# A change to a kernel

A Trainium2 kernel in raw Bass for eight cores. Each change is traced through the code before it is run; then its result is given, and at the end why.

## The inputs

From the reference program:

~~~python
kernel_name = 'mk_decoder_preln_d4_seqx_r8_377e0e'
~~~

The reference program's inputs, by name, type and shape, before any split over the cores:

~~~text
x: float32 [2, 512, 128]
ctx_1024: float32 [2, 77, 128]
mask_BxSxS2_ik1: int32 [2, 512, 77]
mask_Bx1xSxS2_ik1: int32 [2, 1, 512, 77]
mask_BxS_bf1: bool [2, 512]
L0_attn_W: float32 [384, 128]
L0_attn_b: float32 [384]
L0_xattn_gamma: float32 [128]
L0_xattn_beta: float32 [128]
L0_ffn_w1: float32 [8, 128, 128]
L0_ffn_w2: float32 [8, 128, 128]
L0_ffn_w3: float32 [8, 128, 128]
L0_ffn_ws1: float32 [128, 32]
L0_ffn_ws2: float32 [128, 32]
L0_ffn_ws3: float32 [32, 128]
L0_ffn_wr: float32 [128, 8]
L1_attn_Wq: float32 [128, 128]
L1_attn_bq: float32 [128]
L1_attn_Wk: float32 [128, 128]
L1_attn_bk: float32 [128]
L1_attn_Wv: float32 [128, 128]
L1_attn_bv: float32 [128]
L1_attn_Wo: float32 [128, 128]
L1_attn_bo: float32 [128]
L1_attn_head_gates: float32 [16]
L1_attn_rel_bias: float32 [127, 16]
L1_xattn_Wq: float32 [128, 128]
L1_xattn_bq: float32 [128]
L1_xattn_Wk: float32 [128, 128]
L1_xattn_bk: float32 [128]
L1_xattn_Wv: float32 [128, 128]
L1_xattn_bv: float32 [128]
L1_xattn_Wo: float32 [128, 128]
L1_xattn_bo: float32 [128]
L1_ffn_W1: float32 [8, 128, 512]
L1_ffn_b1: float32 [8, 512]
L1_ffn_W2: float32 [8, 512, 128]
L1_ffn_b2: float32 [8, 128]
L1_ffn_Wg: float32 [128, 8]
L1_ffn_bg: float32 [8]
L2_attn_W_hg: float32 [256, 128]
L2_xattn_attn_norm_w: float32 [2, 128]
L2_xattn_Wq: float32 [2, 128, 1024]
L2_xattn_Wk: float32 [2, 128, 1024]
L2_xattn_Wv: float32 [2, 128, 1024]
L2_xattn_Wo: float32 [2, 1024, 128]
L2_xattn_bo: float32 [2, 128]
L2_xattn_cross_norm_w: float32 [2, 128]
L2_xattn_cWq: float32 [2, 128, 1024]
L2_xattn_cWk: float32 [2, 128, 1024]
L2_xattn_cWv: float32 [2, 128, 1024]
L2_xattn_cWo: float32 [2, 1024, 128]
L2_xattn_cbo: float32 [2, 128]
L2_xattn_ff_norm_w: float32 [2, 128]
L2_xattn_ff_w1: float32 [2, 128, 512]
L2_xattn_ff_b1: float32 [2, 512]
L2_xattn_ff_w2: float32 [2, 512, 128]
L2_xattn_ff_b2: float32 [2, 128]
L2_xattn_norm_out_w: float32 [128]
L2_xattn_proj_w: float32 [128, 128]
L2_xattn_proj_b: float32 [128]
L2_ffn_w1: float32 [512, 128]
L2_ffn_b1: float32 [512]
L2_ffn_w2: float32 [128, 512]
L2_ffn_b2: float32 [128]
L3_attn_Wd: float32 [128, 128]
L3_attn_bd: float32 [128]
L3_attn_Wb: float32 [128, 16]
L3_attn_bb: float32 [16]
L3_attn_Wc: float32 [128, 16]
L3_attn_bc: float32 [16]
L3_attn_Wo: float32 [128, 128]
L3_attn_bo: float32 [128]
L3_attn_A: float32 [128, 16]
L3_xattn_Wq: float32 [128, 128]
L3_xattn_bq: float32 [128]
L3_xattn_Wk: float32 [128, 128]
L3_xattn_bk: float32 [128]
L3_xattn_Wv: float32 [128, 128]
L3_xattn_bv: float32 [128]
L3_xattn_Wo: float32 [128, 128]
L3_xattn_bo: float32 [128]
L3_ffn_w_gate: float32 [8, 128]
L3_ffn_w_in: float32 [8, 512, 128]
L3_ffn_w_out: float32 [8, 128, 512]
~~~

## The kernel

This version passes the check below. Parts that the changes do not touch are left out, as marked.

~~~python
from contextlib import ExitStack
import numpy as np
import concourse.bass as bass
from concourse import mybir
F32 = mybir.dt.float32
F32R = mybir.dt.float32r
BF16 = mybir.dt.bfloat16
I32 = mybir.dt.int32
U8 = mybir.dt.uint8
ALU = mybir.AluOpType
ACT = mybir.ActivationFunctionType
AXX = mybir.AxisListType.X
P = 128
CORES, BATCHES = 8, 2
SHARE = CORES // BATCHES
B, T, C = 1, 512, 128
NT = B * T // P
TB = T // P
KC = 77
H = 16
# ... lines 21 to 28 left out
        self.sem = ctx.enter_context(nc.semaphore(name))
        self.base = 0
        self.count = 0
    def step(self):
        self.count += 1
        return 1
    def at(self, n):
        return self.base + n
# ... lines 37 to 40 left out
        self.sem = ctx.enter_context(nc.semaphore(name))
# ... lines 42 to 63 left out
        self.sig = {n: Signal(nc, ctx, n) for n in self.SIGNALS}
        self.bank = [ctx.enter_context(nc.psum_tensor(f"bank{i}", [P, BANK], F32)) for i in range(8)]
# ... lines 66 to 71 left out
        self.xn_t = sb("xn_t", [P, B * T])
# ... lines 73 to 80 left out
def normalise(core, src, ident, mean_free=True, weight=None, keep_rows=None, loads=(), tiles=TB, prefetch=None,
              also_pool=None):
    nc, sig = core.nc, core.sig
# ... lines 84 to 94 left out
    with nc.Block() as block:
# ... lines 96 to 100 left out
        def _(dve):
# ... lines 102 to 104 left out
            if mean_free:
                for t in range(tiles):
                    last = nc.vector.bn_stats(core.stats[:, t, :], src[:, t, :])
                link(dve, last)
                for t in range(tiles):
                    last = nc.vector.bn_aggr(core.mv[:, t, :], core.stats[:, t, :])
# ... lines 111 to 113 left out
            else:
                for t in range(tiles):
                    last = nc.vector.tensor_tensor_reduce(
# ... lines 117 to 170 left out
def project(core, jobs, rope=None, prefetch=None, zeros=(), spread=None):
    nc, sig = core.nc, core.sig
# ... lines 173 to 185 left out
    with nc.Block() as block:
# ... lines 187 to 208 left out
        def _(act):
            for i in by_act:
                dst, lhs, rhs, col, add, _ = plain[i]
# ... lines 212 to 218 left out
        def _(pool):
# ... lines 220 to 223 left out
            for n, i in enumerate(turned):
                dst = plain[i][0]
# ... lines 226 to 231 left out
        def _(dve):
# ... lines 233 to 249 left out
            def take(i):
                dst, lhs, rhs, col, add, _ = plain[i]
# ... lines 252 to 280 left out
def stacked_heads(core, ctx, xt, weights, biases, low_part, scale, q, k, v, gated=None, loads=(), also_pool=None):
    nc, sig = core.nc, core.sig
# ... lines 283 to 345 left out
def causal_attention(core, ctx, q_of, k_of, v_of, dst, ident, wo, causal, prefetch=None, e_room=None, v_bias=None):
    nc, sig = core.nc, core.sig
    units = [(h, qt) for h in range(H) for qt in range(TB)]
    U = len(units)
    JOINT = 4
    NS, NT2, NE, NTS = 4, 2, 6, 6
    LAG, AHEAD = 5, 1
# ... lines 353 to 355 left out
    e_sb = sb("e_sb", [P, NE, T])
    e_t = e_room[:, :NTS * TB * T].rearrange("p (s k q) -> p s k q", k=TB, q=T)
    o_t = core.xn_t
    room = core.xn[:].rearrange("p t c -> p (t c)")
    nmax, den, rden = (room[:, i * U:(i + 1) * U] for i in range(3))
    s_bank, t_bank, o_bank, y_bank = core.bank[0:4], core.bank[4:6], core.bank[6], core.bank[7]
    def value_step(p):
        return TB * JOINT * (p + 1) - 1 + LAG + 2
    value_at = {value_step(p) + k: (p, k) for p in range(groups) for k in range(TB)}
    take_at = {value_step(g) + 4: g for g in range(groups)}
    out_at = {value_step(g) + 7: g for g in range(groups)}
    add_at = {value_step(g) + 9: g for g in range(groups)}
    steps = max(add_at) + 2
    by_pool = [u for u in range(U) if units[u][1] < 2]
    by_dve = [u for u in range(U) if u not in by_pool]
    with nc.Block() as block:
# ... lines 372 to 376 left out
        def _(pe):
            def scores(u):
                h, qt = units[u]
                n = (qt + 1) * P
                if u >= NS:
                    pe.wait_ge(sig["exp_done"].sem, sig["exp_done"].at(u - NS + 1))
                out = s_bank[u % NS][:, :n]
                nc.tensor.matmul(out, q_of(h, qt), k_of(h)[:, :n], start=True, stop=False)
                nc.tensor.matmul(out[:, n - P:n], causal[0], causal[1], start=False, stop=True).then_inc(
                    sig["s_done"].sem, sig["s_done"].step())
            def turn(u):
                h, qt = units[u]
                divided, done = (by_pool, sig["kept"]) if u in by_pool else (by_dve, sig["norm_rows"])
                pe.wait_ge(done.sem, done.at(divided.index(u) + 1))
                if u >= NT2:
                    pe.wait_ge(sig["turn_taken"].sem, sig["turn_taken"].at(u - NT2 + 1))
                for k in range(qt + 1):
                    ins = nc.tensor.transpose(t_bank[u % NT2][:, k * P:(k + 1) * P],
                                              e_sb[:, u % NE, k * P:(k + 1) * P], ident)
                ins.then_inc(sig["turn_done"].sem, sig["turn_done"].step())
            def values(g, k):
                if k == 0:
                    pe.wait_ge(sig["turn_taken"].sem, sig["turn_taken"].at(TB * JOINT * (g + 1)))
                    if g >= 1:
                        pe.wait_ge(sig["o_done"].sem, sig["o_done"].at(g))
                for h in range(JOINT * g, JOINT * (g + 1)):
                    row = (h * 32) % P
                    ins = nc.tensor.matmul(o_bank[row:row + 32, k * P:], v_of(h, k), e_t[:, h % NTS, k, k * P:],
                                           start=k == 0, stop=k == TB - 1)
                if k == TB - 1:
                    ins.then_inc(sig["pv_done"].sem, sig["pv_done"].step())
            def out(g):
                pe.wait_ge(sig["o_done"].sem, sig["o_done"].at(g + 1))
                if g >= 1:
                    pe.wait_ge(sig["out_added"].sem, sig["out_added"].at(g))
                for qt in range(TB):
                    ins = nc.tensor.matmul(y_bank[:, qt * C:(qt + 1) * C], o_t[:, qt * P:(qt + 1) * P], wo(g),
                                           start=True, stop=True)
                ins.then_inc(sig["out_done"].sem, sig["out_done"].step())
# ... lines 416 to 432 left out
        def _(dve):
            link = core.dve_chain.link
            def maxima(u):
                h, qt = units[u]
                dve.wait_ge(sig["s_done"].sem, sig["s_done"].at(u + 1))
                nc.vector.tensor_reduce(nmax[:, u:u + 1], s_bank[u % NS][:, :(qt + 1) * P], AXX, ALU.max,
                                        negate=True).then_inc(sig["max_done"].sem, sig["max_done"].step())
            def divide(u):
                h, qt = units[u]
                dve.wait_ge(sig["exp_done"].sem, sig["exp_done"].at(u + 1))
                ins = nc.vector.reciprocal(rden[:, u:u + 1], den[:, u:u + 1])
                if u in by_pool:
                    ins.then_inc(sig["sum_turned"].sem, sig["sum_turned"].step())
                    return
                link(dve, ins)
                e = e_sb[:, u % NE, :(qt + 1) * P]
                nc.vector.tensor_scalar(e, e, rden[:, u:u + 1], None, ALU.mult).then_inc(
                    sig["norm_rows"].sem, sig["norm_rows"].step())
            def add(g):
                dve.wait_ge(sig["out_done"].sem, sig["out_done"].at(g + 1))
                if g >= 1:
                    dve.wait_ge(sig["out_added"].sem, sig["out_added"].at(g))
                rows = dst[:].rearrange("p t c -> p (t c)")
                nc.vector.tensor_tensor(rows, rows, y_bank[:], ALU.add).then_inc(
                    sig["out_added"].sem, sig["out_added"].step())
# ... lines 458 to 465 left out
        def _(act):
            def exps(u):
                h, qt = units[u]
                n = (qt + 1) * P
                act.wait_ge(sig["max_done"].sem, sig["max_done"].at(u + 1))
                if u >= NE:
                    act.wait_ge(sig["turn_done"].sem, sig["turn_done"].at(u - NE + 1))
                nc.scalar.activation(e_sb[:, u % NE, :n], s_bank[u % NS][:, :n], ACT.Exp, bias=nmax[:, u:u + 1],
                                     accum_out=den[:, u:u + 1]).then_inc(sig["exp_done"].sem, sig["exp_done"].step())
            def copy(u):
                h, qt = units[u]
                n = qt + 1
                act.wait_ge(sig["turn_done"].sem, sig["turn_done"].at(u + 1))
                if h >= NTS:
                    act.wait_ge(sig["pv_done"].sem, sig["pv_done"].at((h - NTS) // JOINT + 1))
                nc.scalar.activation(e_t[:, h % NTS, 0:n, qt * P:(qt + 1) * P],
                                     t_bank[u % NT2][:, :n * P].rearrange("p (k q) -> p k q", q=P), ACT.Copy).then_inc(
                    sig["turn_taken"].sem, sig["turn_taken"].step())
            def take(g):
                act.wait_ge(sig["pv_done"].sem, sig["pv_done"].at(g + 1))
                if g >= 1:
                    act.wait_ge(sig["out_done"].sem, sig["out_done"].at(g))
                nc.scalar.activation(o_t[:], o_bank[:], ACT.Identity, bias=v_bias[:, g:g + 1]).then_inc(
                    sig["o_done"].sem, sig["o_done"].step())
# ... lines 490 to 497 left out
def top_attention(core, ctx, q, k, v, bias, dst, ident, flip, barred, need, wo, bo, v_bias, prefetch=None):
    nc, sig = core.nc, core.sig
    units = [(g, qt, j) for g in range(H // 4) for qt in range(TB) for j in range(4)]
    U, BATCH, NB = len(units), 4, len(units) // 4
    NS, NW, NL, NET = 4, 10, 12, 8
    LATE = 7
    def sb(name, shape, dt=F32):
        return ctx.enter_context(nc.sbuf_tensor(f"{name}_{nc.next_id()}", shape, dt))
    s_sb, work, e_t = sb("t_s", [P, NW, T]), sb("t_work", [P, 2, T]), sb("t_et", [P, NET, TB, P])
# ... lines 507 to 512 left out
    o_t = core.xn_t
    s_bank, t_bank, o_bank, y_bank = core.bank[0:4], core.bank[4:6], core.bank[6], core.bank[7]
    STEPS = U + LATE + 6
    with nc.Block() as block:
# ... lines 517 to 521 left out
        def _(pe):
            def place_bias(u):
                g, qt, j = units[u]
                if u >= NS:
                    pe.wait_ge(sig["counted"].sem, sig["counted"].at(u - NS + 1))
                nc.tensor.matmul(s_bank[u % NS][:], flip, bias(4 * g + j, qt), start=True, stop=False)
            def scores(u):
                g, qt, j = units[u]
                rows = slice(32 * j, 32 * j + 32)
                nc.tensor.matmul(s_bank[u % NS][:], q[rows, g, qt * P:(qt + 1) * P], k[rows, g, :], start=False,
                                 stop=True).then_inc(sig["s_done"].sem, sig["s_done"].step())
# ... lines 533 to 540 left out
            def turn(u):
# ... lines 542 to 552 left out
            def values(b, c):
                g, qt = divmod(b, TB)
                if c == 0:
# ... lines 556 to 558 left out
                    if qt == 0 and g >= 1:
                        pe.wait_ge(sig["o_done"].sem, sig["o_done"].at(g))
# ... lines 561 to 564 left out
                if c == TB - 1:
                    ins.then_inc(sig["pv_done"].sem, sig["pv_done"].step())
            def turn_out(g):
                pe.wait_ge(sig["o_done"].sem, sig["o_done"].at(g + 1))
# ... lines 569 to 572 left out
                ins.then_inc(sig["out_done"].sem, sig["out_done"].step())
            place_bias(0)
            scores(0)
            for i in range(STEPS):
                if 0 <= i - 2 < U:
                    bar_second(i - 2)
                if i + 1 < U:
                    place_bias(i + 1)
                    scores(i + 1)
                b, c = divmod(i - LATE - 4, BATCH)
                if 0 <= b < NB:
                    values(b, c)
                if i < U:
                    bar_first(i)
                if 0 <= i - LATE < U:
                    turn(i - LATE)
                g, late = divmod(i - LATE - 4 - 16, 16)
                if late == 1 and 0 <= g < H // 4 - 1:
                    turn_out(g)
            turn_out(H // 4 - 1)
            pe.wait_ge(sig["sum_turned"].sem, sig["sum_turned"].at(H // 4))
# ... lines 594 to 597 left out
            for qt in range(TB):
                y = s_bank[0][:, qt * C:(qt + 1) * C]
                nc.tensor.matmul(y, o_t[:, qt * P:(qt + 1) * P], wo, start=True, stop=False)
                ins = nc.tensor.matmul(y, core.ones_row[0:1, :], bo, start=False, stop=True)
            ins.then_inc(sig["y_done"].sem, sig["y_done"].step())
        @block.vector
        def _(dve):
            link, mark = core.dve_chain.link, core.dve_chain.mark
            listed = {}
            def first(u):
                dve.wait_ge(sig["s_taken"].sem, sig["s_taken"].at(u + 1))
# ... lines 609 to 612 left out
            def second(u):
                dve.wait_ge(sig["first_barred"].sem, sig["first_barred"].at(u + 1))
                nc.vector.max(best[:, u % NL, 8:16], s_bank[u % NS][:]).then_inc(
                    sig["second_done"].sem, sig["second_done"].step())
            def third(u):
                dve.wait_ge(sig["second_barred"].sem, sig["second_barred"].at(u + 1))
                link(dve, nc.vector.max(best[:, u % NL, 16:24], s_bank[u % NS][:]))
                nc.vector.match_replace(work[:, u % 2, :], best[:, u % NL, 16:24], s_bank[u % NS][:], -3.0e38).then_inc(
# ... lines 621 to 639 left out
            def divide(g):
                heads = y_bank[:].rearrange("p (t j d) -> p t j d", t=TB, j=4)
                dve.wait_ge(sig["out_done"].sem, sig["out_done"].at(g + 1))
                link(dve, nc.vector.reciprocal(rden[:], heads[:, :, :, 8]))
                nc.vector.tensor_tensor(o_q[:, :, 32 * g:32 * g + 32].rearrange("p t (j d) -> p t j d", j=4),
                                        heads[:, :, :, 0:8], wide(rden[:], 8, 3), ALU.mult).then_inc(
                    sig["sum_turned"].sem, sig["sum_turned"].step())
            for i in range(STEPS):
# ... lines 648 to 658 left out
                if late == 2 and 0 <= g < H // 4 - 1:
                    divide(g)
            divide(H // 4 - 1)
            dve.wait_ge(sig["y_done"].sem, sig["y_done"].at(1))
            rows = dst[:].rearrange("p t c -> p (t c)")
            nc.vector.tensor_tensor(rows, rows, s_bank[0][:], ALU.add)
        @block.gpsimd
        def _(pool):
            def mask_first(u):
                pool.wait_ge(sig["s_taken"].sem, sig["s_taken"].at(u + 1))
# ... lines 669 to 690 left out
        def _(act):
            def take_scores(u):
# ... lines 693 to 695 left out
                nc.scalar.activation(s_sb[:, u % NW, :], s_bank[u % NS][:], ACT.Copy).then_inc(
                    sig["s_taken"].sem, sig["s_taken"].step())
            def number(u):
                act.wait_ge(sig["third_done"].sem, sig["third_done"].at(u + 1))
                nc.scalar.activation(unread[:], s_bank[u % NS][:], ACT.Relu, scale=-(2.0 ** -100),
# ... lines 701 to 707 left out
                nc.scalar.activation(low_mask[:, u % 2, :], s, ACT.Relu, bias=least[:, u % NL:u % NL + 1],
                                     scale=-1.0).then_inc(sig["low_masked"].sem, sig["low_masked"].step())
                act.wait_ge(sig["low_masked"].sem, sig["low_masked"].at(u + 1))
                nc.scalar.activation(s, s, ACT.Identity, bias=best[:, u % NL, 0:1], scale=-1.0).then_inc(
                    sig["shifted"].sem, sig["shifted"].step())
            def exps(u):
                act.wait_ge(sig["turn_done"].sem, sig["turn_done"].at(u + 1))
                if u >= NET:
                    act.wait_ge(sig["pv_done"].sem, sig["pv_done"].at(u // BATCH - 1))
                nc.scalar.activation(e_t[:, u % NET].rearrange("p c q -> p (c q)"), t_bank[u % 2][:], ACT.Exp,
                                     scale=-1.0).then_inc(sig["exp_done"].sem, sig["exp_done"].step())
            def take(g):
                act.wait_ge(sig["pv_done"].sem, sig["pv_done"].at(TB * (g + 1)))
                if g >= 1:
                    act.wait_ge(sig["out_done"].sem, sig["out_done"].at(g))
                nc.scalar.activation(o_sb[:], o_bank[:], ACT.Copy).then_inc(sig["o_done"].sem, sig["o_done"].step())
            take_scores(0)
            for i in range(STEPS):
                if 0 <= i - 3 < U:
                    number(i - 3)
                if 0 <= i - LATE - 1 < U:
                    exps(i - LATE - 1)
                if 0 <= i - LATE < U:
                    prepare(i - LATE)
                if i + 1 < U:
                    take_scores(i + 1)
                g, late = divmod(i - LATE - 4 - 16, 16)
                if late == 0 and 0 <= g < H // 4 - 1:
                    take(g)
            take(H // 4 - 1)
            act.wait_ge(sig["raw_ready"].sem, sig["raw_ready"].at(1))
            nc.scalar.activation(o_t[:], o_bank[:], ACT.Identity, bias=v_bias).then_inc(
                sig["act_done"].sem, sig["act_done"].step())
    core.end_region()
def paired_self_attention(core, ctx, q, k, v, scale, key_add, dst, ident, wo, bo, loads=()):
# ... lines 743 to 767 stand in the diff
            def scores(u):
                p, qt, _ = units[u]
                if u >= NS:
                    pe.wait_ge(sig["s_taken"].sem, sig["s_taken"].at(u + 1 - NS + 1))
                for h in range(2):
                    nc.tensor.matmul(s_bank[(u + h) % NS][:], q[rows(h), p, qt * P:(qt + 1) * P], k[rows(h), p, :],
                                     start=True, stop=True).then_inc(sig["s_done"].sem, sig["s_done"].step())
            def turn(u):
                pe.wait_ge(sig["norm_rows"].sem, sig["norm_rows"].at(u + 1))
                if u >= NT2:
                    pe.wait_ge(sig["turn_taken"].sem, sig["turn_taken"].at(u - NT2 + 1))
                for c in range(TB):
                    ins = nc.tensor.transpose(t_bank[u % NT2][:, c * P:(c + 1) * P],
                                              e_sb[:, u % NE, c * P:(c + 1) * P], ident)
                ins.then_inc(sig["turn_done"].sem, sig["turn_done"].step())
            def values(p, c):
                if c == 0:
                    pe.wait_ge(sig["turn_taken"].sem, sig["turn_taken"].at(PER * (p + 1)))
                    if p >= 1:
                        pe.wait_ge(sig["o_done"].sem, sig["o_done"].at(p))
                for h in range(2):
                    at = (2 * p + h) * 64
                    ins = nc.tensor.matmul(o_bank[rows(h), :], v[:, c, at:at + 64], e_t[:, (2 * p + h) % NTS, c, :],
# ... lines 791 to 818 stand in the diff
                e = e_sb[:, u % NE, :]
                pool.wait_ge(sig["sum_turned"].sem, sig["sum_turned"].at(u + 1))
                nc.gpsimd.tensor_scalar(e, e, rden[:, u:u + 1], 1.0, ALU.mult, ALU.mult).then_inc(
                    sig["norm_rows"].sem, sig["norm_rows"].step())
        @block.vector
        def _(dve):
            def maxima(u):
                dve.wait_ge(sig["s_done"].sem, sig["s_done"].at(u + 1))
                if u >= NE:
                    dve.wait_ge(sig["turn_done"].sem, sig["turn_done"].at(u - NE + 1))
                nc.vector.tensor_tensor_reduce(out=e_sb[:, u % NE, :], in0=s_bank[u % NS][:], in1=key_add, scale=-scale,
                                               scalar=3.0e38, op0=ALU.add, op1=ALU.min,
                                               accum_out=least[:, u:u + 1]).then_inc(
                    sig["s_taken"].sem, sig["s_taken"].step())
            def divide(u):
# ... lines 834 to 853 stand in the diff
                act.wait_ge(sig["s_taken"].sem, sig["s_taken"].at(u + 1))
                e = e_sb[:, u % NE, :]
                nc.scalar.activation(e, e, ACT.Exp, bias=least[:, u:u + 1], scale=-1.0,
                                     accum_out=den[:, u:u + 1]).then_inc(sig["exp_done"].sem, sig["exp_done"].step())
            def copy(u):
                p, qt, h = units[u]
                act.wait_ge(sig["turn_done"].sem, sig["turn_done"].at(u + 1))
                if p >= 2:
                    act.wait_ge(sig["pv_done"].sem, sig["pv_done"].at(p - 1))
                nc.scalar.activation(e_t[:, (2 * p + h) % NTS, :, qt * P:(qt + 1) * P],
                                     t_bank[u % NT2][:].rearrange("p (k q) -> p k q", q=P), ACT.Copy).then_inc(
                    sig["turn_taken"].sem, sig["turn_taken"].step())
            def take(p):
                act.wait_ge(sig["pv_done"].sem, sig["pv_done"].at(p + 1))
# ... lines 868 to 880 stand in the diff
    def sb(name, shape, dt=F32):
        return ctx.enter_context(nc.sbuf_tensor(f"{name}_{nc.next_id()}", shape, dt))
    s_bank = core.bank[0]
    t_bank = (core.bank[4], core.bank[7])
    o_bank = core.bank[5]
    e_sb = sb("ce_sb", [P, G, KC])
    s_sb = sb("cs_sb", [P, G, KC])
    e_t = sb("ce_t", [P, G, P])
    mx = sb("cmx", [P, G])
    den = sb("cden", [P, G])
    rden = sb("crden", [P, G])
    o_sb = sb("co_sb", [P, G * C])
    NQ = G // 4
    NU = len(units)
    with nc.Block() as block:
        @block.sync
        def _(sp):
            prefetch(sp)
        @block.tensor
        def _(pe):
            def scores(u):
                if u >= 1:
                    pe.wait_ge(sig["s_taken"].sem, sig["s_taken"].at(u))
                for g in range(G):
                    ins = nc.tensor.matmul(s_bank[:, g * KC:(g + 1) * KC],
                                           q_of(units[u], g), k_of(units[u], g), start=True, stop=True)
                ins.then_inc(sig["s_done"].sem, sig["s_done"].step())
            def turns(u):
                pe.wait_ge(sig["exp_done"].sem, sig["exp_done"].at(u + 1))
                for j in range(NQ):
                    n = NQ * u + j
                    if n >= 2:
                        pe.wait_ge(sig["turn_taken"].sem, sig["turn_taken"].at(n - 1))
                    for g in range(4 * j, 4 * j + 4):
                        ins = nc.tensor.transpose(t_bank[n % 2][:KC, (g % 4) * P:(g % 4 + 1) * P],
                                                  e_sb[:, g, :], ident)
                    ins.then_inc(sig["turn_done"].sem, sig["turn_done"].step())
            def values(u):
                if u >= 1:
                    pe.wait_ge(sig["o_done"].sem, sig["o_done"].at(u))
                pe.wait_ge(sig["turn_taken"].sem, sig["turn_taken"].at(NQ * (u + 1)))
                for g in range(G):
                    ins = nc.tensor.matmul(o_bank[:, g * C:(g + 1) * C], e_t[:KC, g, :],
                                           v_of(units[u], g), start=True, stop=True)
                ins.then_inc(sig["pv_done"].sem, sig["pv_done"].step())
            scores(0)
            for u in range(NU):
                if u + 1 < NU:
                    scores(u + 1)
                turns(u)
                values(u)
        @block.vector
        def _(dve):
            link = core.dve_chain.link
            def front(u):
                dve.wait_ge(sig["s_done"].sem, sig["s_done"].at(u + 1))
                scores = s_bank[:, :G * KC].rearrange("p (g k) -> p g k", k=KC)
                ins = nc.vector.scalar_tensor_tensor(out=s_sb[:], in0=scores, scalar=scale,
                                                     in1=mask[0](units[u], slice(0, G)), op0=ALU.mult, op1=ALU.mult)
                ins.then_inc(sig["s_taken"].sem, sig["s_taken"].step())
                dve.wait_ge(sig["s_taken"].sem, sig["s_taken"].at(u + 1))
                link(dve, nc.vector.tensor_tensor(s_sb[:], s_sb[:], mask[1](units[u], slice(0, G)), ALU.add))
# ... lines 943 to 945 left out
            def back(u):
                dve.wait_ge(sig["exp_done"].sem, sig["exp_done"].at(u + 1))
                link(dve, nc.vector.tensor_reduce(den[:], e_sb[:], AXX, ALU.add))
                link(dve, nc.vector.reciprocal(rden[:], den[:]))
                dve.wait_ge(sig["pv_done"].sem, sig["pv_done"].at(u + 1))
                nc.vector.tensor_tensor(
                    o_sb[:].rearrange("p (g d) -> p g d", d=C), o_bank[:].rearrange("p (g d) -> p g d", d=C),
                    wide(rden[:], C, 2), ALU.mult).then_inc(sig["o_done"].sem, sig["o_done"].step())
                dve.wait_ge(sig["o_done"].sem, sig["o_done"].at(u + 1))
# ... lines 955 to 959 left out
        def _(act):
            for u in range(NU):
# ... lines 962 to 964 left out
                nc.scalar.activation(e_sb[:], s_sb[:], ACT.Exp).then_inc(
                    sig["exp_done"].sem, sig["exp_done"].step())
                for j in range(NQ):
                    n = NQ * u + j
                    act.wait_ge(sig["turn_done"].sem, sig["turn_done"].at(n + 1))
                    if u >= 1:
                        act.wait_ge(sig["pv_done"].sem, sig["pv_done"].at(u))
                    nc.scalar.activation(e_t[:KC, 4 * j:4 * j + 4, :],
                                         t_bank[n % 2][:KC, :].rearrange("p (g q) -> p g q", q=P),
                                         ACT.Copy).then_inc(sig["turn_taken"].sem, sig["turn_taken"].step())
# ... lines 975 to 981 left out
def paired_context_attention(core, ctx, batches, q_of, k_pair, v_of, hd, dst, ident, wo, bo, mask=None,
                             prefetch=None):
    nc, sig = core.nc, core.sig
    units = [(b, p) for b in batches for p in range(H // 2)]
    U = len(units)
    per_group = 1 if hd == 64 else 2
    col = 64 if hd == 64 else 32
    BL = 2 * TB
# ... lines 990 to 993 left out
    LAG, NE = 2 if mask else 3, 4
    e_sb = sb("p_e", [P, NE, BL, KC])
    e_t = sb("p_et", [P, 2, 2, T])
    o_t = sb("p_ot", [P, 2, T])
    mx, den, rden = sb("p_mx", [P, U, BL]), sb("p_den", [P, U, BL]), sb("p_rden", [P, U, BL])
    t_bank, o_bank, y_bank = core.bank[4:6], core.bank[6], core.bank[7]
    group_end = {u: u // per_group for u in range(U) if u % per_group == per_group - 1}
    def s_bank(u, j):
        return core.bank[2 * (u % 2) + j]
    with nc.Block() as block:
# ... lines 1004 to 1008 left out
        def _(pe):
            def scores(u):
                b, p = units[u]
                if u >= 2:
                    pe.wait_ge(sig["s_taken"].sem, sig["s_taken"].at(u - 1))
                for qt in range(TB):
                    ins = nc.tensor.matmul(s_bank(u, qt // 2)[:, qt % 2 * 2 * KC:(qt % 2 + 1) * 2 * KC],
                                           q_of(b, p, qt), k_pair(b, p), start=True, stop=True)
                ins.then_inc(sig["s_done"].sem, sig["s_done"].step())
            def turns(u):
                pe.wait_ge(sig["norm_rows"].sem, sig["norm_rows"].at(u + 1))
                for head in range(2):
                    if u >= 1:
                        pe.wait_ge(sig["turn_taken"].sem, sig["turn_taken"].at(2 * u + head - 1))
                    for qt in range(TB):
                        ins = nc.tensor.transpose(t_bank[head][:KC, qt * P:(qt + 1) * P],
                                                  e_sb[:, u % NE, 2 * qt + head, :], ident)
                    ins.then_inc(sig["turn_done"].sem, sig["turn_done"].step())
            def values(u):
                b, p = units[u]
                g = u // per_group
                pe.wait_ge(sig["turn_taken"].sem, sig["turn_taken"].at(2 * (u + 1)))
                if g >= 1 and u % per_group == 0:
                    pe.wait_ge(sig["o_done"].sem, sig["o_done"].at(g))
                for h in (2 * p, 2 * p + 1):
                    at = h * col % P
                    ins = nc.tensor.matmul(o_bank[at:at + col, :], v_of(b, h), e_t[:, u % 2, h % 2, :],
                                           start=True, stop=True)
                ins.then_inc(sig["pv_done"].sem, sig["pv_done"].step())
            def out(g):
                pe.wait_ge(sig["o_done"].sem, sig["o_done"].at(g + 1))
                if g >= 1:
                    pe.wait_ge(sig["out_added"].sem, sig["out_added"].at(g))
                slot = g % (H // 2 // per_group)
                for qt in range(TB):
                    y = y_bank[:, qt * C:(qt + 1) * C]
                    ins = nc.tensor.matmul(y, o_t[:, g % 2, qt * P:(qt + 1) * P], wo(slot), start=True, stop=slot > 0)
                    if slot == 0:
                        ins = nc.tensor.matmul(y, core.ones_row[0:1, :], bo, start=False, stop=True)
                ins.then_inc(sig["out_done"].sem, sig["out_done"].step())
# ... lines 1049 to 1059 left out
        def _(dve):
# ... lines 1061 to 1063 left out
            def front(u):
# ... lines 1065 to 1071 left out
                if mask is None:
# ... lines 1073 to 1079 left out
                    ins.then_inc(sig["s_taken"].sem, sig["s_taken"].step())
# ... lines 1081 to 1091 left out
            def cover(u):
# ... lines 1093 to 1101 left out
                ins.then_inc(sig["s_taken"].sem, sig["s_taken"].step())
# ... lines 1103 to 1111 left out
            def add(g):
                b = units[g * per_group][0]
                dve.wait_ge(sig["out_done"].sem, sig["out_done"].at(g + 1))
                if g >= 1:
                    dve.wait_ge(sig["out_added"].sem, sig["out_added"].at(g))
                half = dst[:, b * TB:(b + 1) * TB, :].rearrange("p t c -> p (t c)")
                nc.vector.tensor_tensor(half, half, y_bank[:], ALU.add).then_inc(
                    sig["out_added"].sem, sig["out_added"].step())
# ... lines 1120 to 1129 left out
        def _(pool):
            def add_mask(u):
                b, p = units[u]
                s4 = s_sb[:, u % 2].rearrange("p (t h) k -> p t h k", h=2)
                pool.wait_ge(sig["s_taken"].sem, sig["s_taken"].at(u + 1))
                nc.gpsimd.tensor_tensor(s4, s4, wide(mask[1][:, b * TB:(b + 1) * TB, :], 2, 2), ALU.add).then_inc(
                    sig["masked"].sem, sig["masked"].step())
            nc.gpsimd.memset(e_t[64:P], 0.0).then_inc(sig["aux_pool"].sem, sig["aux_pool"].step())
# ... lines 1138 to 1149 left out
        def _(act):
            def exps(u):
                ready = sig["s_taken"] if mask is None else sig["max_done"]
                act.wait_ge(ready.sem, ready.at(u + 1))
                if u >= NE:
                    act.wait_ge(sig["turn_done"].sem, sig["turn_done"].at(2 * (u - NE + 1)))
                nc.scalar.activation(e_sb[:, u % NE], s_sb[:, u % 2], ACT.Exp).then_inc(
                    sig["exp_done"].sem, sig["exp_done"].step())
            def copies(u):
                for head in range(2):
                    act.wait_ge(sig["turn_done"].sem, sig["turn_done"].at(2 * u + head + 1))
                    if u >= 2:
                        act.wait_ge(sig["pv_done"].sem, sig["pv_done"].at(u - 1))
                    nc.scalar.activation(e_t[:KC, u % 2, head, :], t_bank[head][:KC, :], ACT.Copy).then_inc(
                        sig["turn_taken"].sem, sig["turn_taken"].step())
            def take(g):
                act.wait_ge(sig["pv_done"].sem, sig["pv_done"].at((g + 1) * per_group))
                if g >= 2:
                    act.wait_ge(sig["out_done"].sem, sig["out_done"].at(g - 1))
                nc.scalar.activation(o_t[:, g % 2, :], o_bank[:], ACT.Copy).then_inc(
                    sig["o_done"].sem, sig["o_done"].step())
# ... lines 1171 to 1180 left out
def own_context_attention(core, ctx, q, keys, v, dst, ident, wo, bo):
    nc, sig = core.nc, core.sig
# ... lines 1183 to 1186 left out
    high, low, e_sb = (sb(n, [P, H, KC]) for n in ("own_high", "own_low", "own_e"))
    e_t = sb("own_et", [KC, H, P])
    o_sb, o_t = sb("own_o", [P, C]), sb("own_ot", [C, P])
    den, rden = sb("own_den", [P, H]), sb("own_rden", [P, H])
    o_bank, turn_bank, y_bank = core.bank[0][:, :C], core.bank[1][:, :P], core.bank[2][:, :C]
    def heads(g):
        return slice(g * GH, (g + 1) * GH)
    with nc.Block() as block:
        @block.tensor
        def _(pe):
# ... lines 1197 to 1199 left out
            def values(g):
                pe.wait_ge(sig["turn_taken"].sem, sig["turn_taken"].at(g + 1))
                for h in range(g * GH, (g + 1) * GH):
                    ins = nc.tensor.matmul(o_bank[:, h * HD:(h + 1) * HD], e_t[:, h, :], v[:, h * HD:(h + 1) * HD],
                                           start=True, stop=True)
                return ins
# ... lines 1206 to 1212 left out
            values(GROUPS - 1).then_inc(sig["pv_done"].sem, sig["pv_done"].step())
            pe.wait_ge(sig["o_done"].sem, sig["o_done"].at(1))
# ... lines 1215 to 1217 left out
            nc.tensor.matmul(y_bank, core.ones_row[0:1, :], bo, start=False, stop=True).then_inc(
                sig["y_done"].sem, sig["y_done"].step())
        @block.vector
        def _(dve):
            link = core.dve_chain.link
            def lower(g):
                dve.wait_ge(sig["s_done"].sem, sig["s_done"].at(g + 1))
                bank = core.bank[g][:, :GH * KC].rearrange("p (h k) -> p h k", k=KC)
                nc.vector.tensor_scalar(low[:, heads(g), :], bank, 0.0, -1.0, ALU.min, ALU.add).then_inc(
                    sig["s_taken"].sem, sig["s_taken"].step())
# ... lines 1228 to 1231 left out
                dve.wait_ge(sig["s_taken"].sem, sig["s_taken"].at(g + 1))
# ... lines 1233 to 1237 left out
            dve.wait_ge(sig["pv_done"].sem, sig["pv_done"].at(1))
            nc.vector.tensor_tensor(o_sb[:].rearrange("p (h d) -> p h d", d=HD),
                                    o_bank.rearrange("p (h d) -> p h d", d=HD), wide(rden[:], HD, 2),
                                    ALU.mult).then_inc(sig["o_done"].sem, sig["o_done"].step())
            dve.wait_ge(sig["y_done"].sem, sig["y_done"].at(1))
# ... lines 1243 to 1253 left out
                act.wait_ge(sig["s_taken"].sem, sig["s_taken"].at(g + 1))
# ... lines 1255 to 1259 left out
                                     ACT.Copy).then_inc(sig["turn_taken"].sem, sig["turn_taken"].step())
# ... lines 1261 to 1263 left out
def route(core, ctx, wr, row, k, tri, tiles=TB, bank=0, signal="mm_done"):
    nc, sig = core.nc, core.sig
# ... lines 1266 to 1308 left out
def feed_forward(core, ctx, dst, jobs, routing=None, row=None, gate_bias=None, beside=None):
# ... lines 1310 to 1312 left out
    nc, sig = core.nc, core.sig
# ... lines 1314 to 1324 left out
    with nc.Block() as block:
# ... lines 1326 to 1351 left out
                ins.then_inc(sig["y_done"].sem, sig["y_done"].step())
# ... lines 1353 to 1358 left out
                pe.wait_ge(sig["turn_taken"].sem, sig["turn_taken"].at(1))
# ... lines 1360 to 1362 left out
                ins.then_inc(sig["out_done"].sem, sig["out_done"].step())
# ... lines 1364 to 1389 left out
                        act.wait_ge(sig["y_done"].sem, sig["y_done"].at(r - 1))
# ... lines 1391 to 1398 left out
                        sig["turn_taken"].sem, sig["turn_taken"].step())
        @block.vector
        def _(dve):
            def add(r):
                (w, second, down, bias, fn, nch, gate), half = runs[r]
                dve.wait_ge(sig["y_done"].sem, sig["y_done"].at(r + 1))
# ... lines 1405 to 1418 left out
            def add_gate_bias():
                dve.wait_ge(sig["out_done"].sem, sig["out_done"].at(1))
                dve.wait_ge(sig["y_added"].sem, sig["y_added"].at(5))
                rows = dst[:].rearrange("p t c -> p (t c)")
# ... lines 1423 to 1430 left out
                        dve.wait_ge(sig["y_done"].sem, sig["y_done"].at(r - 1))
# ... lines 1432 to 1443 left out
    nc, sig = core.nc, core.sig
    def sb(name):
        return ctx.enter_context(nc.sbuf_tensor(f"{name}_{nc.next_id()}", [P, B, T], F32))
    decay, update, low, value, state = sb("decay"), sb("update"), sb("low"), sb("value"), sb("state")
# ... lines 1448 to 1491 left out
    nc, sig = core.nc, core.sig
    S = 16
# ... lines 1494 to 1520 left out
            pe.wait_ge(sig["turn_taken"].sem, sig["turn_taken"].at(1))
            pe.wait_ge(sig["act_done"].sem, sig["act_done"].at(1))
            nc.tensor.matmul(core.bank[2][:, :C], own_t[:], w["ss_wo"], start=True, stop=True).then_inc(
                sig["y_done"].sem, sig["y_done"].step())
            for b in range(B):
                pe.wait_ge(sig["o_done"].sem, sig["o_done"].at(b + 1))
# ... lines 1527 to 1529 left out
                ins.then_inc(sig["pv_done"].sem, sig["pv_done"].step())
# ... lines 1531 to 1549 left out
                sig["turn_taken"].sem, sig["turn_taken"].step())
# ... lines 1551 to 1590 left out
                    sig["o_done"].sem, sig["o_done"].step())
            dve.wait_ge(sig["pv_done"].sem, sig["pv_done"].at(1))
            link(dve, nc.vector.tensor_tensor(ysum[:], core.bank[6][:, 0:TB], own, ALU.mult))
            link(dve, nc.vector.tensor_reduce(yown[:], ysum[:], AXX, ALU.add))
            dve.wait_ge(sig["y_done"].sem, sig["y_done"].at(1))
# ... lines 1596 to 1599 left out
    nc, sig = core.nc, core.sig
# ... lines 1601 to 1608 left out
        for sem, value in loads:
# ... lines 1610 to 1621 left out
def bit_feed_forward(core, ctx, weights, b1_rows, b2_row, ident, experts, loads=()):
    nc, sig = core.nc, core.sig
# ... lines 1624 to 1639 left out
    with nc.Block() as block:
        @block.tensor
        def _(pe):
            def multiply_experts(half):
                if half:
                    pe.wait_ge(sig["o_done"].sem, sig["o_done"].at(half))
                experts[0](half, expert_bank).then_inc(sig["pv_done"].sem, sig["pv_done"].step())
            def turn(t):
                if t in by_dve:
                    pe.wait_ge(sig["norm_rows"].sem, sig["norm_rows"].at(t + 1))
                else:
                    pe.wait_ge(sig["kept"].sem, sig["kept"].at(t - 1))
                nc.tensor.transpose(x_bank[t // 2][:, t % 2 * P:(t % 2 + 1) * P], centred[:, t, :], ident).then_inc(
                    sig["norm_turned"].sem, sig["norm_turned"].step())
# ... lines 1654 to 1658 left out
                    pe.wait_ge(sig["turn_taken"].sem, sig["turn_taken"].at(t - 1))
# ... lines 1660 to 1664 left out
                pe.wait_ge(sig["turn_taken"].sem, sig["turn_taken"].at(t + 1))
# ... lines 1666 to 1668 left out
                ins.then_inc(sig["y_done"].sem, sig["y_done"].step())
# ... lines 1670 to 1689 left out
        def _(dve):
# ... lines 1691 to 1695 left out
                    sig["s_taken"].sem, sig["s_taken"].step())
# ... lines 1697 to 1707 left out
                dve.wait_ge(sig["y_done"].sem, sig["y_done"].at(t + 1))
# ... lines 1709 to 1712 left out
            for t in range(NT):
                last = nc.vector.bn_stats(core.stats[:, t, :], core.x_sb[:, t, :])
            link(dve, last)
            for t in range(NT):
                last = nc.vector.bn_aggr(core.mv[:, t, :], core.stats[:, t, :])
# ... lines 1718 to 1734 left out
            rows = core.x_sb[:].rearrange("p t c -> p (t c)")
# ... lines 1736 to 1774 left out
                act.wait_ge(sig["pv_done"].sem, sig["pv_done"].at(half + 1))
                nc.scalar.activation(experts[1](half), expert_bank[:], ACT.Copy).then_inc(
                    sig["o_done"].sem, sig["o_done"].step())
# ... lines 1778 to 1785 left out
                act.wait_ge(sig["s_taken"].sem, sig["s_taken"].at(t + 1))
# ... lines 1787 to 1795 left out
                    act.wait_ge(sig["y_done"].sem, sig["y_done"].at(t - 1))
                nc.scalar.activation(hq_t[:, t % 2, :, :].rearrange("p c q -> p (c q)"), turn_bank[t % 2][:],
                                     ACT.Identity, bias=minus_round[:]).then_inc(
                    sig["turn_taken"].sem, sig["turn_taken"].step())
    core.end_region()
def linear_experts(core, ctx, dst, both, routing):
    nc, sig = core.nc, core.sig
# ... lines 1803 to 1811 left out
                                 start=True, stop=True).then_inc(sig["y_done"].sem, sig["y_done"].step())
# ... lines 1813 to 1823 left out
                        dve.wait_ge(sig["y_done"].sem, sig["y_done"].at(half + 1))
# ... lines 1825 to 1845 left out
LATE = [(f"l3x_{m}", c) for m, c in OWN_CONTEXT] + [("own", SHARE), ("own_ident", T)] + [
# ... lines 1847 to 1862 left out
def views(tile, pack, at=0):
# ... lines 1864 to 1868 left out
def decoder(nc, d):
    with ExitStack() as ctx:
        core = Core(nc, ctx)
        sig = core.sig
# ... lines 1873 to 1886 left out
        core.ones_row = row["ones_row"]
        ident = w["ident"]
        core.ident = ident
        core.warm = const_sb[:, :BANK]
# ... lines 1891 to 1902 left out
        with ExitStack() as scope:
# ... lines 1904 to 1947 left out
            def small_self(name, prefetch=None, also_pool=None, loads=(), gates=None):
                with ExitStack() as s:
# ... lines 1950 to 1960 left out
                    def rows(h):
                        return slice(32 * (h % 4), 32 * (h % 4) + 32)
# ... lines 1963 to 1970 left out
            with ExitStack() as s:
                m01, mneg = masks["mask0"]
                def finish(dve, u, o_sb):
                    link = core.dve_chain.link
                    for g in range(TB):
                        last = nc.vector.bn_stats(core.stats[:, g, :], o_sb[:, g * C:(g + 1) * C])
                    link(dve, last)
                    for g in range(TB):
                        last = nc.vector.bn_aggr(core.mv[:, g, :], core.stats[:, g, :])
# ... lines 1980 to 1983 left out
                    for g in range(TB):
                        last = nc.vector.tensor_scalar(o_sb[:, g * C:(g + 1) * C], o_sb[:, g * C:(g + 1) * C],
# ... lines 1986 to 1999 left out
        normalise(core, core.x_sb, ident, loads=[(load["ffn0"], LOADED), (load["rows"], 16)])
# ... lines 2001 to 2008 left out
        normalise(core, core.x_sb, ident, loads=[(load["toeplitz"], 16 * H), (load["small"], 16)])
# ... lines 2010 to 2038 left out
        normalise(core, core.x_sb, ident, loads=[(load["small"], 16)])
        small_context("l1x", mask=masks["mask4"], prefetch=fetch_inner)
        normalise(core, core.x_sb, ident, loads=[(load["ffn1"], LOADED), (load["small"], 16)])
# ... lines 2042 to 2051 left out
        normalise(core, core.x_sb, ident, loads=[(load["small"], 16)])
# ... lines 2053 to 2144 left out
                                         stop=True).then_inc(sig["y_done"].sem, sig["y_done"].step())
# ... lines 2146 to 2148 left out
                        dve.wait_ge(sig["y_done"].sem, sig["y_done"].at((b + 1) * TB))
# ... lines 2150 to 2152 left out
        both = sb("expert_product", [P, 8, C])
# ... lines 2154 to 2166 left out
        normalise(core, core.x_sb, ident, loads=[(load["late"], 16)])
        with ExitStack() as s:
            state_space(core, s, w)
        normalise(core, core.x_own, ident, tiles=1)
# ... lines 2171 to 2179 left out
        normalise(core, core.x_own, ident, loads=[(load["ffn3"], LOADED)], tiles=1)
# ... lines 2181 to 2191 left out
    at = 0
# ... lines 2193 to 2278 left out
    for half in range(2):
# ... lines 2280 to 2306 left out
    at = np.arange(-(T - 1), T) + 63
    at = np.clip(np.where(at < 0, at + table.shape[0], at), 0, table.shape[0] - 1)
# ... lines 2309 to 2313 left out
    for core in range(CORES):
# ... lines 2315 to 2331 left out
~~~

## The check

Each version is built for the chip and then run in the instruction-level simulator with its race detector on. The run must end, and the outputs must be finite and agree with the reference within bounds. A version can fail by a data race, a semaphore race, a deadlock, NaN or inf, wrong values, a read of memory that it has not written, or a refusal by the build. The simulator fills memory that was never written with NaN and refuses most reads of bytes that still belong to an earlier tile.

## Change 1, to the kernel above

~~~diff
--- before.py
+++ after.py
@@ -743,25 +743,24 @@
     nc, sig = core.nc, core.sig
     PAIRS = H // 2
     units = [(p, qt, h) for p in range(PAIRS) for qt in range(TB) for h in range(2)]
-    U, PER = len(units), 2 * TB
-    NS, NE, NT2, NTS = 4, 6, 2, 4
-    LAG, AHEAD = 5, 2
-    first_value = LAG + 3
-    out_after = first_value + TB + 1
+    U, PER, STEPS = len(units), 2 * TB, H * TB // 2
+    NS, NE, NT2, NTS = 4, 8, 2, 4
+    LAG = 2
+    LAST = PAIRS - 1
     def sb(name, shape):
         return ctx.enter_context(nc.sbuf_tensor(f"{name}_{nc.next_id()}", shape, F32))
     e_sb, e_t = sb("w_e", [P, NE, T]), sb("w_et", [P, NTS, TB, T])
-    o_t = core.xn_t
+    o_t, last_t = core.xn_t, e_sb[:, 0, :]
     room = core.xn[:].rearrange("p t c -> p (t c)")
     least, den, rden = (room[:, i * U:(i + 1) * U] for i in range(3))
     s_bank, t_bank, o_bank, y_bank = core.bank[0:4], core.bank[4:6], core.bank[6], core.bank[7]
-    value_at = {PER * p + PER - 1 + first_value - 2 + c: (p, c) for p in range(PAIRS) for c in range(TB)}
-    take_at = {PER * p + PER - 1 + first_value - 2 + TB: p for p in range(PAIRS)}
-    out_at = {PER * p + PER - 1 + out_after - 1: p for p in range(PAIRS)}
-    add_at = {i + 2: p for i, p in out_at.items()}
-    steps = max(add_at) + 1
+    last_bank = s_bank[0:2]
+    value_at = {TB * p + TB + LAG + c: (p, c) for p in range(LAST) for c in range(TB)}
+    take_at = {TB * p + 2 * TB + LAG: p for p in range(LAST)}
     def rows(h):
         return slice(64 * h, 64 * h + 64)
+    def queries(half):
+        return slice(half * T // 2, (half + 1) * T // 2)
     with nc.Block() as block:
         @block.tensor
         def _(pe):
@@ -791,28 +790,48 @@
                                            start=c == 0, stop=c == TB - 1)
                 if c == TB - 1:
                     ins.then_inc(sig["pv_done"].sem, sig["pv_done"].step())
+            def last_values(half):
+                pe.wait_ge(sig["turn_taken"].sem, sig["turn_taken"].at(PER * LAST + (half + 1) * PER // 2))
+                pe.wait_ge(sig["s_taken"].sem, sig["s_taken"].at(U - 3 + half))
+                for c in range(TB):
+                    for h in range(2):
+                        at = (2 * LAST + h) * 64
+                        ins = nc.tensor.matmul(last_bank[half][rows(h), :T // 2], v[:, c, at:at + 64],
+                                               e_t[:, (2 * LAST + h) % NTS, c, queries(half)], start=c == 0,
+                                               stop=c == TB - 1)
+                ins.then_inc(sig["pv_done"].sem, sig["pv_done"].step())
             def out(p):
                 pe.wait_ge(sig["o_done"].sem, sig["o_done"].at(p + 1))
-                if p >= 1:
-                    pe.wait_ge(sig["out_added"].sem, sig["out_added"].at(p))
-                last = p == PAIRS - 1
                 for qt in range(TB):
                     y = y_bank[:, qt * C:(qt + 1) * C]
-                    ins = nc.tensor.matmul(y, o_t[:, qt * P:(qt + 1) * P], wo(p), start=True, stop=not last)
-                    if last:
-                        ins = nc.tensor.matmul(y, core.ones_row[0:1, :], bo, start=False, stop=True)
+                    if p == 0:
+                        nc.tensor.matmul(y, core.ones_row[0:1, :], bo, start=qt == 0, stop=False)
+                    ins = nc.tensor.matmul(y, o_t[:, qt * P:(qt + 1) * P], wo(p), start=False, stop=False)
                 ins.then_inc(sig["out_done"].sem, sig["out_done"].step())
+            def last_out(half):
+                pe.wait_ge(sig["o_done"].sem, sig["o_done"].at(LAST + half + 1))
+                for qt in range(half * TB // 2, (half + 1) * TB // 2):
+                    ins = nc.tensor.matmul(y_bank[:, qt * C:(qt + 1) * C], last_t[:, qt * P:(qt + 1) * P], wo(LAST),
+                                           start=False, stop=qt == TB - 1)
+                if half == 1:
+                    ins.then_inc(sig["y_done"].sem, sig["y_done"].step())
             for sem, value in loads:
                 pe.wait_ge(sem, value)
-            for i in range(-AHEAD, steps):
-                if i % 2 == 0 and i + AHEAD < U:
-                    scores(i + AHEAD)
-                if LAG <= i < U + LAG:
-                    turn(i - LAG)
-                if i in value_at:
-                    values(*value_at[i])
-                if i in out_at:
-                    out(out_at[i])
+            for n in range(-1, STEPS + LAG):
+                if n + 1 < STEPS:
+                    scores(2 * n + 2)
+                if n >= LAG:
+                    turn(2 * (n - LAG))
+                    turn(2 * (n - LAG) + 1)
+                if n in value_at:
+                    values(*value_at[n])
+                if n in take_at:
+                    out(take_at[n])
+            last_values(0)
+            out(LAST - 1)
+            last_values(1)
+            last_out(0)
+            last_out(1)
         @block.gpsimd
         def _(pool):
             for u in range(U):
@@ -834,20 +853,14 @@
                 dve.wait_ge(sig["exp_done"].sem, sig["exp_done"].at(u + 1))
                 nc.vector.reciprocal(rden[:, u:u + 1], den[:, u:u + 1]).then_inc(
                     sig["sum_turned"].sem, sig["sum_turned"].step())
-            def add(p):
-                dve.wait_ge(sig["out_done"].sem, sig["out_done"].at(p + 1))
-                if p >= 1:
-                    dve.wait_ge(sig["out_added"].sem, sig["out_added"].at(p))
-                held = dst[:].rearrange("p t c -> p (t c)")
-                nc.vector.tensor_tensor(held, held, y_bank[:], ALU.add).then_inc(
-                    sig["out_added"].sem, sig["out_added"].step())
-            for i in range(steps):
-                if i < U:
-                    maxima(i)
-                if 2 <= i < U + 2:
-                    divide(i - 2)
-                if i in add_at:
-                    add(add_at[i])
+            for u in range(U + 2):
+                if u < U:
+                    maxima(u)
+                if u >= 2:
+                    divide(u - 2)
+            dve.wait_ge(sig["y_done"].sem, sig["y_done"].at(1))
+            held = dst[:].rearrange("p t c -> p (t c)")
+            nc.vector.tensor_tensor(held, held, y_bank[:], ALU.add)
         @block.scalar
         def _(act):
             def exps(u):
@@ -868,13 +881,22 @@
                 if p >= 1:
                     act.wait_ge(sig["out_done"].sem, sig["out_done"].at(p))
                 nc.scalar.activation(o_t[:], o_bank[:], ACT.Copy).then_inc(sig["o_done"].sem, sig["o_done"].step())
-            for i in range(steps):
-                if LAG <= i < U + LAG:
-                    copy(i - LAG)
-                if i < U:
-                    exps(i)
-                if i in take_at:
-                    take(take_at[i])
+            def last_take(half):
+                act.wait_ge(sig["pv_done"].sem, sig["pv_done"].at(LAST + half + 1))
+                nc.scalar.activation(last_t[:, queries(half)], last_bank[half][:, :T // 2], ACT.Copy).then_inc(
+                    sig["o_done"].sem, sig["o_done"].step())
+            for n in range(STEPS + LAG):
+                if n in take_at:
+                    take(take_at[n])
+                for u in (2 * n, 2 * n + 1):
+                    if u < U:
+                        exps(u)
+                for u in (2 * (n - LAG), 2 * (n - LAG) + 1):
+                    if u >= 0:
+                        copy(u)
+            take(LAST - 1)
+            last_take(0)
+            last_take(1)
     core.end_region()
 def context_attention(core, ctx, units, G, q_of, k_of, v_of, scale, ident, mask, finish, prefetch):
     nc, sig = core.nc, core.sig
~~~

### Trace

1. The diff, hunk by hunk.
- Header: STEPS=32, NE 6→8, LAG 5→2 (in steps of two units), LAST=7. `last_t = e_sb[:, 0, :]`, `last_bank = s_bank[0:2]`, new `value_at`/`take_at` for p<7.
- PE: `last_values(half)` goes into banks 0 and 1. `out` and `last_out` accumulate all pairs in y_bank (bank 7) with the bias first. `last_out` raises y_done. The loop is rewritten.
- DVE: `add` and out_added are removed, and one add follows y_done.
- ACT: `last_take` is added, and the loop order becomes take, exps, copy.

2. Constants. PAIRS=8, TB=4, so U=64, PER=8 and STEPS=64/2=32. PE runs n=-1..33. scores(2n+2) covers 0,2,...,62. Turns at n=2..33 cover units 0..63. ACT runs n=0..33: exps covers 0..63 under `u < U`, and copy covers 0..63 under `u >= 0`. DVE runs maxima 0..63 and divide 0..63. Every unit is handled once.

3. Score banks. scores(u) waits for s_taken u-2 and writes banks u%4 and (u+1)%4. scores(4) waits for 2, so units 0 and 1 have left banks 0 and 1. scores(62) waits for 60, so units 58 and 59 have left banks 2 and 3. s_done rises by one per unit, which matches maxima's `at(u + 1)`.

4. e_sb with eight slots. maxima(8) waits for turn_done 1, so slot 0 has been transposed. maxima(63) waits for 56, which covers unit 55 in slot 7. exps follows s_taken, the reciprocal follows exp_done, the Pool multiply follows sum_turned, and turn follows norm_rows. No wait on this chain was removed. Growth is 2 slots × 2048 B = 4 KiB per partition. The scope's total cannot be formed from the printed lines.

5. Can the new interleaving stall? ACT step n needs exps(2n+1), hence maxima(2n+1). That needs scores(2n), issued at PE step n-1, and turn_done 2n-6, which is unit 2n-7 at PE step n-2. PE's turn(2n-7) needs turn_taken 2n-8, which is copy(2n-9) at ACT step n-3. Before maxima(2n+1), DVE has divide(2n-2), which needs exps(2n-2) from ACT step n-1. All of these point backwards.
Within one step, ACT's copy(2n-4) and copy(2n-3) need PE's turns of step n. Turn(2n-3) needs turn_taken 2n-4, which is copy(2n-5) from step n-1. At n=2, turn(0) and turn(1) have no turn_taken wait. No cycle arises here.

6. Values, take and out for p=0: values at n=6..9, take at ACT n=10, out at PE n=10. values(0,0) waits for turn_taken 8; copy(7) is at ACT n=5. At PE n=10, values(1,0) waits for turn_taken 16 (copy(15), ACT n=9) and o_done 1. take(0) is the first act of ACT n=10 and needs only pv_done 1 from PE n=9. out(0) follows.
Middle, p=3: values at 18..21, take/out at 22. take(3) waits for out_done 3, from out(2) at PE n=18.
Last in the loop, p=6: values at 30..33. Its take_at would be 34, outside both loops. Is it lost? `take(LAST - 1)` and `out(LAST - 1)` after the loops do it, waiting for pv_done 7, out_done 6 (out(5) at n=30) and o_done 7.

7. e_t slots. copy for p=2 writes slots 0,1 and waits for pv_done 1, which PE n=9 gives; copy(16) is at ACT n=10. For p=7, slots 14%4=2 and 3 were last read by values(5); the wait is pv_done 6. In general copy(8p) at ACT 4p+2 needs values(p-2,3) at PE 4p+1. PE reaches that with copies up to 8p-3, from ACT step 4p. Neither order nor reuse fails.

8. last_values. For half 0 turn_taken is 56+4=60, so units 56..59 (queries 0..255 for both heads) are copied. s_taken 61 means maxima(60) has left bank 0. For half 1 the values are 64 and 62, so unit 61 has left bank 1. Banks 2 and 3 may still be read by maxima(62) and (63), but they are other banks. `rows(h)` puts the two heads in partitions 0..63 and 64..127. Their interleaved groups share a bank but not a quadrant, and the Trainium skill's PSUM page says that a start clears bits only over the quadrants written, so the groups are independent.

9. last_t is e_sb slot 0, and its last tenant is unit 56. last_take(0) waits for pv_done 8. Seven come from values and the eighth from last_values(0), which itself followed turn_taken 60; so turn(56), its copy, its exps and the Pool multiply are finished. last_take(1) waits for 9 and writes columns 256..511, while last_out(0) reads 0..255. last_out waits for o_done 8 and 9; seven takes plus two last_takes give exactly those. Both halves are written before they are read. The ACT read of bank 0 may overlap PE's writes to bank 1, again different banks. The shapes are [128,128] fp32 stationary against wo(7), the same kind of operand as o_t.

10. Tail order. PE: last_values(0), out(6), last_values(1), last_out(0), last_out(1). ACT: take(6), last_take(0), last_take(1). take(6) needs pv_done 7, from PE n=33. out(6) needs o_done 7, from take(6). last_values(1) needs turn_taken 64, from the ACT loop. The tail drains.

11. Accumulation in y_bank. Do the four column blocks destroy each other? At p=0 only the qt=0 bias matmul starts; it writes 128 partitions and so clears the bits of the whole bank. The qt=1..3 bias matmuls have start=False, find clear bits and overwrite. Each following o_t matmul finds set bits and adds. No later start touches bank 7: scores use 0..3, transposes 4..5, values 6 and last_values 0..1. The old code restarted per column block for every pair; now that would lose sums, and `start=False` in later pairs avoids it. `stop` falls only on the final matmul, and the PSUM page says that stop has no effect of its own on the chip. The bias is added once in both versions.

12. Removed waits. out_added kept PE from overwriting bank 7 while DVE read it. DVE now reads bank 7 only after y_done 1, raised on the last matmul; the skill's TensorE page has matmuls completing in program order. o_t reuse still rests on out_done. take(p) waits for out_done p, so out(p-1) has finished reading. o_bank reuse still rests on o_done p in values. y_done is raised once here, by PE, and its name is used elsewhere through core.sig.

13. New operands. `last_bank[half][:, :T // 2]` is 256 fp32 in one bank, read by ACT. ones_row and bo are now used at out(0), after PE's `loads` waits, as before. The final tensor_tensor has a single PSUM input. The lines that allocate the caller's q, k, v are left out, so the 4 KiB cannot be placed against the limit.

14. Weighing. No wait was found short and no bytes unguarded. The riskiest access is the reuse of slot 0 and bank 0 for the last pair; it is closed by turn_taken 60 together with `at(U - 3 + half)` and pv_done 8. The single start in bank 7 is the second risk, closed by the bank-wide clearing of bits. What remains open is the extra 4 KiB of SBUF. The forecast is a pass.

Verdict before the run: it passes the check (chance of passing: 84 in 100).

### Result

The version passed the check. It also gave the right result on a Trainium2 chip.

## Why change 1 passed

A near version failed with a data race:

~~~text
PsumBankConflict: PSUM bank conflict (core 0): Activation READ(bank0) and the earlier PE WRITE(bank0) both use PSUM bank 0, partitions 0-31, and nothing orders them: the earlier instruction is PE instruction #2347 and engine Activation is only synchronized with PE instructions through #2338.
Prior Instruction I-8058 :  PE Matmult out=[dt.float32@bank0_set+256:[[512, 64], [1, 256]]] in=[dt.float32@w_et_7454_set+5376:[[8192, 128], [1, 256]], dt.float32@v64_7218_set+2944:[[4096, 128], [1, 64]]] start_tensor_calc=False stop_tensor_calc=False tile_size=(128, 64) tile_position=(0, 0) 
[cut]
~~~

From that version to this one (the hunks that bear on the fault; 3 others are left out):

~~~diff
--- before.py
+++ after.py
@@ -755,5 +755,5 @@
     least, den, rden = (room[:, i * U:(i + 1) * U] for i in range(3))
     s_bank, t_bank, o_bank, y_bank = core.bank[0:4], core.bank[4:6], core.bank[6], core.bank[7]
-    last_bank = s_bank[0]
+    last_bank = s_bank[0:2]
     value_at = {TB * p + TB + LAG + c: (p, c) for p in range(LAST) for c in range(TB)}
     take_at = {TB * p + 2 * TB + LAG: p for p in range(LAST)}
@@ -793,10 +793,9 @@
             def last_values(half):
                 pe.wait_ge(sig["turn_taken"].sem, sig["turn_taken"].at(PER * LAST + (half + 1) * PER // 2))
-                if half == 0:
-                    pe.wait_ge(sig["s_taken"].sem, sig["s_taken"].at(U - 3))
+                pe.wait_ge(sig["s_taken"].sem, sig["s_taken"].at(U - 3 + half))
                 for c in range(TB):
                     for h in range(2):
                         at = (2 * LAST + h) * 64
-                        ins = nc.tensor.matmul(last_bank[rows(h), queries(half)], v[:, c, at:at + 64],
+                        ins = nc.tensor.matmul(last_bank[half][rows(h), :T // 2], v[:, c, at:at + 64],
                                                e_t[:, (2 * LAST + h) % NTS, c, queries(half)], start=c == 0,
                                                stop=c == TB - 1)
@@ -888,5 +884,5 @@
             def last_take(half):
                 act.wait_ge(sig["pv_done"].sem, sig["pv_done"].at(LAST + half + 1))
-                nc.scalar.activation(last_t[:, queries(half)], last_bank[:, queries(half)], ACT.Copy).then_inc(
+                nc.scalar.activation(last_t[:, queries(half)], last_bank[half][:, :T // 2], ACT.Copy).then_inc(
                     sig["o_done"].sem, sig["o_done"].step())
             for n in range(STEPS + LAG):
~~~

The easiest place to break is the tail. PE issues `last_values(0)`, `out(LAST - 1)`, `last_values(1)`, and nothing makes `last_values(1)` wait for `last_take(0)`: its waits are turn_taken 64 and s_taken 62, and o_done 8 is awaited only in `last_out(0)`. So ACT may read half 0 while PE writes half 1.

`last_bank = s_bank[0:2]` with `last_bank[half]` puts the halves in banks 0 and 1. `at(U - 3 + half)` gives 61 and 62, so units 60 and 61 have left those banks. `last_take` reads the same `last_bank[half]`.

The near version kept both halves in bank 0 at disjoint columns. Its message shows a PE write at +256 of bank 0. The input offsets give c=2, h=0: 5376 = 2·2048 + 2·512 + 256 and 2944 = 2·1024 + 896. That is the fifth matmul of `last_values(1)`. The ACT read is likely `last_take(0)`, covered only through #2338, likely the matmul raising pv_done 8. Four matmuls of `out(6)` and five more give #2347.

The deciding rule, named by the message and stated by the Trainium skill's PSUM page, is that two engines must not use one bank and quadrant unordered, even at disjoint columns.

The trace in hindsight. The forecast was right. Step 9 decided it: it saw that the ACT read of bank 0 may overlap PE's writes for half 1 and closed this with "again different banks", which is exactly what the near version lacked. Step 8's counts 60, 61, 64 and 62 recount correctly, as do the loop trips in steps 5 to 7. One remark in step 8 is false, without effect on the verdict: it says that maxima(62) and maxima(63) may still be reading banks 2 and 3. ACT runs exps(63), which waits for s_taken 64, before copy(59), both in its step n=31, so turn_taken 60 already implies that every maxima has finished. The doubt of steps 4 and 13, whether the extra 4 KiB of SBUF fits, rested on left-out lines; the pass settles it. The chip run also gave the right result with the single `start=qt == 0` in bank 7 from step 11.

To carry over. When a change splits a PSUM result into halves so that one engine drains the first while PE computes the second, check that the halves lie in different banks or that a wait orders the read before the next write; disjoint columns of one bank and quadrant are not enough.
